# A change to a kernel

A Trainium2 kernel in raw Bass. Each change is traced through the code before it is run; then its result is given, and at the end why.

## The inputs

From the reference program:

~~~python
kernel_name = 'mk_prb_d1_jaxref_r2_1632b0'
~~~

The reference program's inputs, by name, type and shape:

~~~text
L0_attn_x: float32 [8, 1024, 512]
L0_attn_wq: float32 [512, 16, 32]
L0_attn_wk: float32 [512, 16, 32]
L0_attn_wv: float32 [512, 16, 32]
L0_attn_wo: float32 [512, 512]
L0_attn_omega: float32 [128, 32]
L0_attn_ln1_g: float32 [512]
L0_attn_ln1_b: float32 [512]
L0_attn_w1: float32 [512, 2048]
L0_attn_b1: float32 [2048]
L0_attn_w2: float32 [2048, 512]
L0_attn_b2: float32 [512]
L0_attn_ln2_g: float32 [512]
L0_attn_ln2_b: float32 [512]
L0_ffn_W_r: float32 [512, 512]
L0_ffn_W_k: float32 [512, 512]
L0_ffn_W_v: float32 [512, 512]
L0_ffn_mu_r: float32 [512]
L0_ffn_mu_k: float32 [512]
~~~

## The kernel

This version passes the check below. Parts that the changes do not touch are left out, as marked.

~~~python
import concourse.bass as bass
from concourse import mybir
from collections import namedtuple
from contextlib import ExitStack, nullcontext
FP32 = mybir.dt.float32
FP32R = mybir.dt.float32r
ALU = mybir.AluOpType
ACT = mybir.ActivationFunctionType
AX = mybir.AxisListType
P = 128
D = 512
H = 16
KD = D // H
M = 128
FF = 2048
NC = D // P
HC = P // KD
FC = FF // P
KW = KD + 2
TG = 2
GT = TG * P
W = D
KB = 1024
SBUF_START, SBUF_END = 16512, 229344
ATTEND = (("wk_hi", 8192), ("wk_lo", 8192), ("wr_hi", 8192), ("wr_lo", 8192), ("mix0_hi", 4096), ("mix0_lo", 4096),
# ... lines 26 to 33 left out
ATTEND_LATE = (("sq", 128), ("top", 128), ("below", 128), ("den", 128), ("rden", 128), ("mask", 32), ("n1_stats", 64),
               ("n1_mv", 32), ("n1_base", 32), ("n1_negmean", 32), ("n1_power", 32), ("n1_rstd", 32), ("n1_shift", 32),
               ("gain", 2048), ("offset", 2048), ("y_turned", 4096))
FFN_ALONE = (("hid0", 2048), ("hid1", 2048), ("bias2", 2048), ("gain2", 2048), ("offset2", 2048), ("bias1", 64),
             ("n2_stats", 64), ("n2_base", 32), ("n2_negmean", 32), ("n2_power", 32), ("n2_rstd", 32), ("n2_shift", 32))
FFN_LATE = (("t3_2_lo", 1024), ("t3_3_hi", 1024), ("t3_3_lo", 1024), ("t3_4_hi", 1024),
            ("t3_4_lo", 1024), ("t3_5_hi", 1024), ("t3_5_lo", 1024), ("t3_6_hi", 1024), ("t3_6_lo", 1024),
            ("t3_7_lo", 1024), ("hs", 2048))
FFN_OVER = (("wa0_hi", "wk_hi", 0), ("wa0_lo", "wk_hi", 4096), ("wb0_hi", "wk_hi", 8192), ("wb0_lo", "wk_hi", 12288),
# ... lines 43 to 58 left out
KEYS_OVER = (("wk_hi", "wk_hi", 0), ("wk_lo", "wk_lo", 0), ("wq_hi", "wr_hi", 0), ("wq_lo", "wr_lo", 0),
# ... lines 60 to 67 left out
SHARED = (("wk_hi", (P, NC, D), FP32R), ("wk_lo", (P, NC, D), FP32R), ("wr_hi", (P, NC, D), FP32R),
# ... lines 69 to 75 left out
KEYS_LATE = (("z_sum", 8192), ("z_all", 8192), ("kv_out", 2176), ("fold_rows", 128), ("z_turned", 2048), ("z_rows", 256), ("floor", 512), ("om4", 512),
             ("sq", 128), ("top", 128), ("below", 128), ("n0_stats", 64), ("n0_mv", 32), ("n0_base", 32),
             ("n0_negmean", 32), ("n0_power", 32), ("n0_rstd", 32), ("n0_shift", 32))
USCALE = float(KD) ** -0.25
FLOOR = 1e-6 * float(M) ** 0.5
EPS0, EPS1 = 1e-5, 1e-6
TERMS = ((0, 0), (0, 1), (1, 0))
class Scope:
    def __init__(self, nc, name, places=None, shared=()):
        self.nc, self.name, self.places, self.shared, self.sems = nc, name, places, shared, []
    def sbuf_tensor(self, name, shape, dt):
        if name in self.shared:
            return nullcontext(self.shared[name])
        if self.places is None:
            return self.nc.sbuf_tensor(self.name + name, shape, dt)
        return nullcontext(self.nc.alloc_sbuf_tensor_at(self.name + name, shape, dt, offset=self.places[name]))
    def psum_tensor(self, name, shape, dt):
        return self.nc.psum_tensor(self.name + name, shape, dt)
    def sem(self, name):
        self.sems.append(self.nc.alloc_semaphore(self.name + name))
        return self.sems[-1]
def end_of(nc, *scopes):
    nc.all_engine_barrier()
    nc.clear_and_free_semaphores([s for scope in scopes for s in scope.sems])
    nc.all_engine_barrier()
Early = namedtuple("Early", "scope q_loaded x_loaded mu_loaded carried diff_ready mix_full mix_hi mix_ready sums_stored")
Programs = namedtuple("Programs", "sync gpsimd scalar vector tensor scope")
def lay_out(at, *tensors):
    places = {}
    for name, size in tensors:
        places[name] = at
        at += size
    assert at <= SBUF_END
    return places, at
def tile_of(cols, t):
    return cols.rearrange("p (n t) -> p t n", t=TG)[:, t]
def load_turned(sp, dst, src, loaded):
    for b in range(HC):
        sp.dma_start(dst[b * KD:(b + 1) * KD, :, :].rearrange("p c (a n) -> p c a n", a=HC),
                     src.rearrange("(a i) (c b) n -> b i c a n", a=HC, b=HC)[b]).then_inc(loaded, 16)
class Bank:
    def __init__(self, mem, ctx, name):
        self.t = ctx.enter_context(mem.psum_tensor(name, [P, W], FP32))
        self.full = mem.sem(name + "_full")
        self.free = mem.sem(name + "_free")
BankAt = namedtuple("BankAt", "t")
class Pair:
    def __init__(self, mem, ctx, name, shape):
        self.hi = ctx.enter_context(mem.sbuf_tensor(name + "_hi", shape, FP32R))
        self.lo = ctx.enter_context(mem.sbuf_tensor(name + "_lo", shape, FP32R))
    def __getitem__(self, key):
        return (self.hi[key], self.lo[key])
def f32(ap):
    return ap.bitcast(FP32)
def wait(eng, sem, value):
    if isinstance(value, int) and value <= 0:
        return
    eng.wait_ge(sem, value)
def wait_alone(eng, sem, value, passed):
    wait(eng, sem, value)
    eng.sem_inc(passed, 1)
def product(pe, out, stationary, moving, start, stop):
    for n, (a, b) in enumerate(TERMS):
        last = pe.matmul(out, stationary[a], moving[b], start=start and n == 0,
                         stop=stop and n == len(TERMS) - 1)
    return last
def halves(bank):
    return bank.t[:, :].rearrange("p (a n) -> p a n", a=2)
def by_half(bank):
    return bank[:, :].rearrange("p (a n) -> p a n", a=2)
def by_head(bank):
    return bank[:, :].rearrange("p (h k) -> p h k", h=H)
def by_group(dram):
    return dram.rearrange("(g t p) d -> g p t d", t=TG, p=P)
def by_pairs(dram):
    return dram.rearrange("(g p t) d -> g p t d", t=TG, p=P)
def row_on_all(vector, n):
    return vector.rearrange("(a n) -> a n", a=1).broadcast_to([P, n])
def make_identity(pool, ident, made):
    pool.memset(ident[:, :], 0.0).then_inc(made, 1)
    pool.wait_ge(made, 1)
    pool.affine_select(out=ident[:, :], in_=ident[:, :], compare_op=ALU.not_equal, fill=1.0, base=0,
                       pattern=[[-1, P]], channel_multiplier=1).then_inc(made, 1)
def split_weights(mem, ctx, name, weights, stages, banks=(), ident=None):
    loaded = [mem.sem(f"{name}_loaded{s}") for s in range(len(stages))]
    turned_full = mem.sem(name + "_turned")
# ... lines 162 to 175 left out
    every = range(len(weights))
    def load(sp, part=every):
        for n in part:
            src = weights[n][0]
            if n >= ns:
                sp.wait_ge(done, through[n - ns])
            sp.dma_start(stages[n % ns], src).then_inc(loaded[n % ns], 16)
    def turn(pe, at):
        for k, (n, _, _, fill, m) in enumerate(steps):
            if k not in at:
                continue
            pe.wait_ge(loaded[n % ns], 16 * (n // ns + 1))
            if fill >= len(banks):
                pe.wait_ge(done, k - len(banks) + 1)
            for c in range(NC):
                last = pe.transpose(banks[fill % len(banks)].t[:, c * P:(c + 1) * P],
                                    stages[n % ns][:, m, c * P:(c + 1) * P], ident[:, :])
            last.then_inc(turned_full, 1)
    def hi(act, part=every, at=range(len(steps))):
        for k, (n, src, dst, fill, _) in enumerate(steps):
            if n not in part or k not in at:
                continue
            if fill is None:
                act.wait_ge(loaded[n % ns], 16 * (n // ns + 1))
            else:
                act.wait_ge(turned_full, fill + 1)
            act.activation(dst[0], src, ACT.Copy).then_inc(rounded, 1)
    def lo(dve, part=every, at=range(len(steps))):
        for k, (n, src, dst, _, _) in enumerate(steps):
            if n not in part or k not in at:
                continue
            dve.wait_ge(rounded, k + 1)
            dve.tensor_tensor(dst[1], src, f32(dst[0]), ALU.subtract).then_inc(done, 1)
    return load, turn, hi, lo, done, through
class Norm:
    def __init__(self, mem, ctx, name, eps):
        def sb(n, shape):
            return ctx.enter_context(mem.sbuf_tensor(f"{name}_{n}", shape, FP32))
# ... lines 214 to 225 left out
    def init(self, pool):
        pool.memset(self.power[:, :], -0.5).then_inc(self.root, 1)
    def reduce(self, dve, g, tiles):
        c, n = self.chain, 6
        for t in range(TG):
            dve.bn_stats(self.stats[:, t, :], tiles[t]).then_inc(c, 1)
        for t in range(TG):
            wait_alone(dve, c, g * n + 1 + t, self.passed)
            dve.bn_aggr(self.mv[:, t, :], self.stats[:, t, :]).then_inc(c, 1)
        dve.wait_ge(c, g * n + 4)
        dve.tensor_scalar(self.base[:, :], self.mv[:, :, 1], self.eps, None, ALU.add).then_inc(c, 1)
        dve.tensor_scalar(self.negmean[:, :], self.mv[:, :, 0], -1.0, None, ALU.mult).then_inc(c, 1)
    def invert(self, pool, g):
        pool.wait_ge(self.chain, g * 6 + 6)
        pool.wait_ge(self.root, g + 1)
        pool.tensor_tensor(self.rstd[:, :], self.base[:, :], self.power[:, :], ALU.pow).then_inc(self.root, 1)
        pool.wait_ge(self.root, g + 2)
        pool.tensor_tensor(self.shift[:, :], self.negmean[:, :], self.rstd[:, :], ALU.mult).then_inc(self.ready, 1)
PE_KEYS_END = (("keys", "k", 0, -1), ("keys", "k", 1, -1), ("keys", "kv", 0, -3), ("keys", "proj", 0, -2),
               ("keys", "q", 0, -1), ("keys", "q", 1, -1), ("keys", "proj", 1, -2), ("keys", "fold", 0, -3),
               ("keys", "v", 0, -1), ("keys", "v", 1, -1), ("next", "turn", 0, 0), ("keys", "kv", 0, -2),
               ("keys", "proj", 0, -1), ("next", "turn", 1, 0), ("next", "turn", 2, 0), ("next", "turn", 3, 0),
               ("next", "turn", 4, 0), ("next", "turn", 5, 0), ("keys", "fold", 0, -2), ("keys", "proj", 1, -1),
               ("next", "turn", 6, 0), ("next", "turn", 7, 0), ("next", "turn", 8, 0), ("next", "turn", 9, 0),
               ("next", "turn", 10, 0), ("next", "turn", 11, 0), ("keys", "kv", 0, -1), ("keys", "fold", 0, -1))
DVE_KEYS_END = (("keys", "v_sum", 1, -2), ("keys", "sq_q", 0, -2), ("keys", "sq_q", 1, -2), ("keys", "turn_k", 0, -1),
                ("keys", "turn_k", 1, -1), ("keys", "kv", 0, -3), ("keys", "top", 0, -2), ("keys", "sq", 0, -1),
                ("keys", "z", 0, -3), ("keys", "turn_q", 0, -1), ("keys", "top", 1, -2), ("keys", "sq", 1, -1),
                ("keys", "turn_q", 1, -1), ("keys", "sq_q", 0, -1), ("keys", "sq_q", 1, -1), ("next", "first", 0, 0),
                ("keys", "kv", 0, -2), ("keys", "top", 0, -1), ("next", "lo", 0, 0), ("next", "lo", 1, 0),
                ("next", "lo", 2, 0), ("keys", "z", 0, -2), ("next", "mixed", 0, 0), ("keys", "top", 1, -1),
# ... lines 257 to 260 left out
ACT_KEYS_END = (("keys", "k", 0, -1), ("keys", "k", 1, -1), ("keys", "exp", 0, -2), ("keys", "exp", 1, -2),
# ... lines 262 to 270 left out
POOL_KEYS_END = (("keys", "z", 0, -2), ("keys", "z", 1, -2), ("keys", "z", 2, -2), ("keys", "z", 3, -2),
# ... lines 272 to 274 left out
                 ("keys", "z", 6, -1), ("keys", "z", 7, -1))
SP_KEYS_END = (("next", "w", 0, 0), ("next", "w", 1, 0), ("next", "w", 2, 0), ("keys", "u", 0, -2),
               ("keys", "kt_out", 0, -1), ("keys", "kt_in", 0, -1), ("next", "w", 3, 0), ("next", "w", 4, 0),
               ("keys", "u", 0, -1), ("next", "x", 0, 0), ("next", "mu", 0, 0), ("next", "w", 5, 0),
               ("keys", "sums", 0, -2), ("next", "w", 6, 0), ("next", "q", 0, 0), ("next", "w", 7, 0),
               ("keys", "sums", 0, -1))
def keys_pass(nc, places, shared, early, wo, w_r, w_k, w_v, mu_r, mu_k, x, wq, wk, wv, omega, xn_d, xT_d, xt_d, kt_d, u_d, kv_d, n_batches, groups_per_batch):
    G = n_batches * groups_per_batch
    GB = groups_per_batch
    x_g, xn_g = by_pairs(x), by_pairs(xn_d)
    mem = Scope(nc, "keys_", places, {name: shared[name] for name in ("omegaT", "ident", "sq_all")})
    ctx = ExitStack()
    with ctx:
        def sb(name, shape, dt=FP32):
            return ctx.enter_context(mem.sbuf_tensor(name, shape, dt))
        def sem(name):
            return mem.sem(name)
        w = {n: Pair(mem, ctx, "w" + n, [P, NC, D]) for n in "qkv"}
        omT = sb("omegaT", [P, M])
        ident = sb("ident", [P, P])
# ... lines 295 to 321 left out
        kv_out = sb("kv_out", [P, H, KW])
        norm = Norm(mem, ctx, "n0", EPS0)
        w_next = {n: (shared[f"w{n}_hi"], shared[f"w{n}_lo"]) for n in ("k", "r", "v", "o")}
        qT_next, mix_next = shared["qT"], (shared["mix0_hi"], shared["mix0_lo"])
        xT_next, mu_next = shared["xTf"], shared["mu"]
        diff_next, mixed_next = shared["diff"], shared["mixed"]
        ring = [ctx.enter_context(mem.psum_tensor(f"ring{n}", [P, W], FP32)) for n in range(3)]
        sums = ctx.enter_context(mem.psum_tensor("sums", [P, W], FP32))
        feat = [Bank(mem, ctx, f"feat{j}") for j in range(HC)]
        k_bank, q_bank, v_bank = (ring[0], ring[1]), (ring[2], ring[0]), (ring[1], ring[2])
        sp_passed, pool_passed = sem("sp_passed"), sem("pool_passed")
        ident_made = sem("ident_made")
        omega_loaded, omega_turned = sem("omega_loaded"), sem("omega_turned")
        omega_ready = sem("omega_ready")
        x_loaded, xn_ready, xn_stored = sem("x_loaded"), sem("xn_ready"), sem("xn_stored")
        first_turned, x_split = sem("first_turned"), sem("x_split")
# ... lines 338 to 341 left out
        k_full, k_free = [sem(f"k_full{t}") for t in range(TG)], [sem(f"k_free{t}") for t in range(TG)]
# ... lines 343 to 352 left out
        sums_stored = early.sums_stored
# ... lines 354 to 374 left out
        load_next, turn_next, hi_next, lo_next, next_split, next_through = split_weights(
            mem, ctx, "w2", next_halves, next_stages, next_banks, ident)
        def matrix(n):
            return range(n * n_w // 3, (n + 1) * n_w // 3)
        def pieces(g):
            return range(NC) if g == G - 1 else range((g + 1) % GB, (g + 1) % GB + 1) if g >= GB - 1 else ()
        def pieces_before(g):
            return max(0, g - GB + 1)
        def fold_bank(g, c):
            return feat[c].t if g == G - 1 else sums
        def first_bank(n):
            return (sums, ring[2])[n]
        def rows(j):
            return slice(j * KD, (j + 1) * KD)
        PE_BODY = [("k", 0, 1), ("k", 1, 1), ("kv", 0, -1), ("proj", 0, 0), ("q", 0, 1), ("q", 1, 1), ("v", 0, 1),
                   ("proj", 1, 0), ("fold", 0, -1), ("v", 1, 1)]
        DVE_BODY = [("v_sum", 1, 0), ("sq_q", 0, 0), ("sq_q", 1, 0), ("turn_k", 0, 1), ("turn_k", 1, 1),
                    ("kv", 0, -1), ("top", 0, 0), ("sq", 0, 1), ("stats", 0, 3), ("z", 0, -1), ("split", 0, 2), ("split", 1, 2),
                    ("top", 1, 0), ("sq", 1, 1), ("v_sum", 0, 1), ("turn_q", 0, 1), ("turn_q", 1, 1), ("turn_x", 0, 3)]
        ACT_BODY = [("k", 0, 1), ("k", 1, 1), ("exp", 0, 0), ("exp", 1, 0), ("exp", 2, 0), ("exp", 3, 0),
                    ("split", 0, 2), ("split", 1, 2), ("q", 0, 1), ("q", 1, 1), ("norm", 0, 3), ("v_out", 0, 1),
                    ("fold", 0, -1), ("exp", 4, 0), ("exp", 5, 0), ("exp", 6, 0), ("exp", 7, 0), ("v_out", 1, 1)]
        POOL_BODY = [("z", 0, 0), ("z", 1, 0), ("stats", 0, 3), ("z", 2, 0), ("z", 3, 0), ("z", 4, 0), ("z", 5, 0),
                     ("z", 6, 0), ("z", 7, 0)]
        SP_BODY = [("u", 0, 0), ("xt_in", 0, 2), ("kt_out", 0, 1), ("kt_in", 0, 1), ("whole", 0, 2), ("sums", 0, -1),
                   ("x", 0, 4), ("xn", 0, 3), ("xt_out", 0, 3)]
        HEAD = [("x", 0, 0), ("stats", 0, 0), ("weights", 0, 0), ("norm", 0, 0), ("first", 0, 0), ("first", 1, 0),
# ... lines 402 to 408 left out
        def run(eng, do, order, head=HEAD):
            def body(g, b, i):
                for job, n, lead in order:
                    if isinstance(g, int) and not 0 <= g + lead < G:
                        continue
                    own_b, own_i = (i + lead) // GB, (i + lead) % GB
                    if job == "fold" and not pieces(g + lead) or job == "sums" and NC - 1 not in pieces(g + lead):
                        continue
                    do(job, n, g + lead, b + own_b if own_b else b, own_i)
            for job, n, g in head:
                do(job, n, g, 0, g)
            for g in range(G - 2):
                body(g, g // GB, g % GB)
        def last_groups(do, do_next, order):
            for where, job, n, g in order:
                if where == "next":
                    do_next(job, n)
                elif job == "fold" and not pieces(G + g) or job == "sums" and NC - 1 not in pieces(G + g):
                    continue
                else:
                    do(job, n, G + g, (G + g) // GB, (G + g) % GB)
        block = ctx.enter_context(nc.Block())
        @block.sync
        def _(sp):
            for j in range(HC):
                sp.dma_start(om4[:, j * KD:(j + 1) * KD], omega).then_inc(omega_loaded, 16)
            def do(job, n, g, b, i):
                if job == "x":
                    wait(sp, xn_ready, TG * g)
                    sp.dma_start(xin[:, :, :], x_g[g]).then_inc(x_loaded, 16)
                    if isinstance(g, int) and g == 0:
                        load_w(sp)
# ... lines 441 to 443 left out
                if job == "xt_out":
                    wait_alone(sp, x_turned, TG * g + TG, sp_passed)
                    sp.dma_start(xt_d[g], xn_turned[:, :, :, :].rearrange("p b j t -> p b (j t)")).then_inc(xt_stored, 16)
                if job == "xt_in":
                    sp.wait_ge(xt_stored, 16 * g + 16)
# ... lines 449 to 529 left out
            def do_next(job, n):
                if job == "diff":
                    pool.wait_ge(early.carried, 1)
                    pool.wait_ge(early.x_loaded, 16)
                    pool.wait_ge(u_turned, TG * G)
                    pool.tensor_tensor(diff_next[:, :, :], xT_next[:, :, 1:1 + GT], xT_next[:, :, 0:GT], ALU.subtract)\
                        .then_inc(early.diff_ready, 1)
                if job == "mix":
                    pool.wait_ge(early.mix_hi, 1)
                    pool.tensor_tensor(mix_next[1][:, :, :], mixed_next[:, :, :], f32(mix_next[0][:, :, :]), ALU.subtract)\
                        .then_inc(early.mix_ready, 1)
# ... lines 541 to 608 left out
            def do_next(job, n):
                if job == "hi":
                    for t in range(TG):
                        act.wait_ge((k_full, q_full, v_full, v_full)[n // 4][t], G)
                    hi_next(act, at=(n,))
                if job == "mix":
                    act.wait_ge(early.mix_full, 1)
                    act.activation(mix_next[0][:, :, :], mixed_next[:, :, :], ACT.Copy).then_inc(early.mix_hi, 1)
# ... lines 617 to 619 left out
        def _(dve):
# ... lines 621 to 699 left out
            def do_next(job, n):
                if job == "first":
                    for t in range(TG):
                        dve.wait_ge(sq_ready[t], G)
                    dve.memset(xT_next[:, :, 0:1], 0.0).then_inc(early.carried, 1)
                if job == "lo":
                    lo_next(dve, at=(n,))
                if job == "mixed":
                    dve.wait_ge(early.mu_loaded, 16 * 2)
                    dve.wait_ge(early.diff_ready, 1)
                    dve.wait_ge(k_turned, TG * G)
                    for c in range(NC):
                        last_mix = dve.scalar_tensor_tensor(out=mixed_next[:, c, :], in0=diff_next[:, c, :],
                                                            scalar=mu_next[:, 0, c:c + 1], in1=xT_next[:, c, 0:GT],
                                                            op0=ALU.mult, op1=ALU.add)
                    last_mix.then_inc(early.mix_full, 1)
            run(dve, do, DVE_BODY)
            last_groups(do, do_next, DVE_KEYS_END)
        @block.tensor
        def _(pe):
            pe.wait_ge(omega_loaded, 16 * HC)
            pe.wait_ge(ident_made, 2)
            pe.transpose(sums[:, 0:P], om4[:, :], ident[:, :]).then_inc(omega_turned, 1)
            pe.wait_ge(omega_ready, 1)
            def do(job, n, g, b, i):
# ... lines 725 to 731 left out
                if job in ("q", "k", "v"):
# ... lines 733 to 741 left out
                    if job == "q":
# ... lines 743 to 745 left out
                        else:
                            pe.wait_ge(k_free[0], g + 1)
                    if job == "v":
                        bank, full = v_bank[n], v_full[n]
                        pe.wait_ge((k_free[1], q_free[0])[n], g + 1)
                    for c in range(NC):
                        tile = [tile_of(part, n) for part in xT[g % 2][:, c, :]]
# ... lines 753 to 805 left out
                        last.then_inc(folded, 1)
            def do_next(job, n):
                if job == "turn":
                    if n < len(ring):
                        pe.wait_ge((q_free[1], v_free[0], v_free[1])[n], G)
                    turn_next(pe, (n,))
            run(pe, do, PE_BODY)
            last_groups(do, do_next, PE_KEYS_END)
    end_of(nc, mem)
AttendLeft = namedtuple("AttendLeft", "mix_full mix_ready carried k_full r_full out_full out_free wo_full wo_free num_full "
                        "num_free o_ready belowT_ready feat_full feat_free ka_ready "
                        "r_stored y_stored yT_stored part_stored")
def attend_pass(nc, places, shared, early, ln1_g, ln1_b, w2, xn_d, xT_d, u_d, kv_d, y_d, yT_d, r_d,
                den_d, rden_d, part_d, n_batches, groups_per_batch):
    G = n_batches * groups_per_batch
    GB = groups_per_batch
    S = GB * GT
    xn_g, y_g, r_g = by_pairs(xn_d), by_pairs(y_d), by_group(r_d)
    mem = Scope(nc, "attend_", places, shared)
    ctx = ExitStack()
    with ctx:
        def sb(name, shape, dt=FP32):
            return ctx.enter_context(mem.sbuf_tensor(name, shape, dt))
        def sem(name):
            return mem.sem(name)
        w = {n: Pair(mem, ctx, "w" + n, [P, NC, D]) for n in ("k", "r", "v", "o")}
        omT = sb("omegaT", [P, M])
        ident = sb("ident", [P, P])
# ... lines 834 to 863 left out
        part = sb("part", [P, 4, D // 2])
        part_out = [sb("part_out", [P, 3, 2, D // 2], FP32R), sb("part_last", [P, 1, 2, D // 2], FP32R)]
        turn = ctx.enter_context(mem.psum_tensor("turn", [P, W], FP32))
        feat = [Bank(mem, ctx, f"feat{j}") for j in range(HC)]
        num = Bank(mem, ctx, "num")
        num_bank = [num.t, turn]
        gated = [Bank(mem, ctx, f"gated{t}") for t in range(TG)]
        sp_passed = sem("sp_passed")
        mask_made, pick_ready = sem("mask_made"), sem("pick_ready")
        consts_loaded = sem("consts_loaded")
        q_loaded, x_loaded, xb_loaded = (early.q_loaded, sem("q_loaded1")), early.x_loaded, sem("xb_loaded")
        kv_loaded = sem("kv_loaded")
        kvz_cleared, kvz_ready = sem("kvz_cleared"), sem("kvz_ready")
        carried, diff_ready = early.carried, early.diff_ready
        mix_full, mix_hi, mix_ready = early.mix_full, early.mix_hi, early.mix_ready
        act_k2_ready, ka_hi, ka_ready = sem("act_k2_ready"), sem("ka_hi"), sem("ka_ready")
        k_full, k_free = [sem(f"k_full{n}") for n in range(2)], [sem(f"k_free{n}") for n in range(2)]
        r_full, r_free = [sem(f"r_full{n}") for n in range(2)], [sem(f"r_free{n}") for n in range(2)]
        out_full, out_free = [sem(f"out_full{n}") for n in range(2)], [sem(f"out_free{n}") for n in range(2)]
        wo_full, wo_free = [sem(f"wo_full{n}") for n in range(2)], [sem(f"wo_free{n}") for n in range(2)]
        r_stored = sem("r_stored")
        top_ready, below_chain = sem("top_ready"), sem("below_chain")
        below_turned, belowT_ready = sem("below_turned"), sem("belowT_ready")
# ... lines 887 to 894 left out
        PE_BODY = [("num", 0, -1), ("num", 1, -1), ("num", 2, -1), ("num", 3, -1), ("max", 0, 0), ("k", 0, 0),
                   ("max", 1, 0), ("k", 1, 0), ("r", 0, 0), ("below", 0, 0), ("feat", 0, 0), ("r", 1, 0), ("out", 0, 0),
                   ("feat", 1, 0), ("out", 1, 0), ("wo", 0, -1), ("wo", 1, -1)]
        DVE_BODY = [("top", 0, 0), ("top", 1, 0), ("recip", 0, -1), ("below", 0, 0), ("mix", 0, 1), ("exp", 0, 0),
                    ("o", 0, -1), ("out", 0, 0), ("turn_y", 0, -2), ("hi", 1, 0), ("out", 1, 0), ("mix", 1, 1), ("wo", 0, -1),
                    ("wo", 1, -1), ("stats", 0, -1), ("part_lo", 0, 0)]
        ACT_BODY = [("num", 0, -1), ("num", 1, -1), ("num", 2, -1), ("num", 3, -1), ("norm", 0, -2), ("k", 0, 0),
                    ("k", 1, 0), ("below", 0, 0), ("kv", 0, 0), ("r", 0, 0), ("exp", 0, 0), ("mix", 0, 1), ("r", 1, 0),
                    ("oT", 0, -1), ("exp", 1, 0), ("mix", 1, 1), ("part_hi", 0, 0)]
        POOL_BODY = [("diff", 0, 1), ("k", 0, 0), ("k", 1, 0), ("norm", 0, -2), ("mix", 0, 1), ("oT", 0, -1),
                     ("stats", 0, -1), ("mix", 1, 1),
                   ("part_sums", 0, 0)]
        SP_BODY = [("load_x", 0, 1), ("q", 0, 1), ("den_store", 0, -1), ("den_load", 0, -1), ("rden_store", 0, -1),
# ... lines 908 to 910 left out
        HEAD = [("mix", 1)]
        OF_BATCH = {"kv": 0, "part_load": 0, "part_sums": 0, "part_hi": 1, "part_lo": 2, "part_store": 3}
        def run(eng, do, order):
            def body(g, b, i):
                for job, n, lead in order:
                    if isinstance(g, int) and not 0 <= g + lead < G:
                        continue
                    if job in OF_BATCH and i != OF_BATCH[job]:
                        continue
                    do(job, n, g + lead, b, (i + lead) % GB)
            for job, n in HEAD:
                do(job, n, 0, 0, 0)
            for g in range(G - 1):
                body(g, g // GB, g % GB)
        def load_kv(sp, b):
            sp.wait_ge(early.sums_stored, 16 * b + 16)
            sp.dma_start(kv_in[:, :, :, :].rearrange("p c j k -> p (c j k)"), kv_d[b]).then_inc(kv_loaded, 16)
        def sync(sp):
            load_kv(sp, 0)
# ... lines 930 to 932 left out
            def do(job, n, g, b, i):
# ... lines 934 to 937 left out
                if job == "load_x":
                    wait_alone(sp, carried, g + 1, sp_passed)
                    sp.dma_start(xT[:, :, 1:1 + GT], xT_d[g]).then_inc(x_loaded, 16)
                if job == "kv":
                    wait_alone(sp, kvz_ready, 2 * b + 2, sp_passed)
                    if not (isinstance(b, int) and b == n_batches - 1):
                        load_kv(sp, b + 1)
                if job == "part_load":
                    wait_alone(sp, part_ready, 2 * b, sp_passed)
                    sp.dma_start(part[:, :, :].rearrange("p (a d) k -> p a (d k)", a=2),
                                 w2.rearrange("(n a p) k -> n p a k", a=2, p=P)[b]).then_inc(part_loaded, 16)
                if job == "part_store":
                    wait_alone(sp, part_ready, 2 * b + 2, sp_passed)
                    for at, src in zip((slice(0, 3), slice(3, 4)), part_out):
                        sp.dma_start(part_d[b][:, at, :, :], f32(src[:, :, :, :])).then_inc(part_stored, 16)
                if job == "den_store":
                    wait_alone(sp, num.free, NC * g + NC, sp_passed)
                    sp.dma_start(den_d[g], raw[0:P:KD, :, GT:2 * GT]).then_inc(den_stored, 16)
                if job == "den_load":
                    wait_alone(sp, den_stored, 16 * g + 16, sp_passed)
# ... lines 958 to 983 left out
                if job == "store_yT":
                    wait_alone(sp, y_turns, TG * g + TG, sp_passed)
                    sp.dma_start(yT_d[g], y_turned[:, :, :, :].rearrange("p b j t -> p b (j t)")).then_inc(yT_stored, 16)
            run(sp, do, SP_BODY)
            return do
        def gpsimd(pool):
# ... lines 990 to 996 left out
            def do(job, n, g, b, i):
                if job == "diff":
                    pool.wait_ge(x_loaded, 16 * g + 16)
                    pool.wait_ge(carried, g + 1)
                    wait(pool, mix_full, 2 * g)
                    pool.tensor_tensor(diff[:, :, :], xT[:, :, 1:1 + GT], xT[:, :, 0:GT], ALU.subtract)\
                        .then_inc(diff_ready, 1)
# ... lines 1004 to 1034 left out
            def exps(cc, j, g):
                act.wait_ge(feat[j].full, 4 * g + 3 + cc)
                act.activation(feat[j].t[:, :], feat[j].t[:, :], ACT.Exp).then_inc(e_ready[j], 1)
# ... lines 1038 to 1096 left out
        def vector(dve):
            def do(job, n, g, b, i):
                if job == "mix":
# ... lines 1100 to 1106 left out
                    if n == 1 and i == GB - 1:
                        dve.wait_ge(mix_full, 2 * g + 2)
                        dve.memset(xT[:, :, 0:1], 0.0).then_inc(carried, 1)
                    elif n == 1:
                        dve.wait_ge(mix_full, 2 * g + 2)
                        dve.tensor_copy(xT[:, :, 0:1], xT[:, :, GT:GT + 1]).then_inc(carried, 1)
                if job == "top":
                    for j in range(HC):
# ... lines 1115 to 1171 left out
        def tensor(pe):
            def rows(j):
                return slice(j * KD, (j + 1) * KD)
            def do(job, n, g, b, i):
                if job == "max":
                    pe.wait_ge(q_loaded[g % 2], 64 * (g // 2) + 64)
                    for c in range(NC):
                        for j in range(HC):
# ... lines 1180 to 1224 left out
                    pe.wait_ge(oT_ready, g + 1)
                    pe.wait_ge(out_free[n], min(g + 2, G) if isinstance(g, int) else g + 2)
                    for c in range(NC):
                        last = product(pe, gated[n].t[:, :], [tile_of(part, n) for part in oT[:, c, :]], w["o"][:, c, :],
                                       start=c == 0, stop=c == NC - 1)
                    last.then_inc(wo_full[n], 1)
                if job == "k":
                    pe.wait_ge(mix_ready, 2 * g + 1)
                    wait(pe, out_free[n], g)
                    wait(pe, wo_free[n], g - 1)
                    for a in range(2):
                        at = 2 * n + a
                        for c in range(NC):
                            last = product(pe, gated[n].t[:, a * GT:(a + 1) * GT], w["k"][:, c, at * P:(at + 1) * P],
                                           mix[0][:, c, :], start=c == 0, stop=c == NC - 1)
                    last.then_inc(k_full[n], 1)
                if job == "r":
                    pe.wait_ge(mix_ready, 2 * g + 2)
                    pe.wait_ge(k_free[n], g + 1)
                    for c in range(NC):
                        last = product(pe, gated[n].t[:, :], mix[1][:, c, n * P:(n + 1) * P], w["r"][:, c, :],
# ... lines 1246 to 1256 left out
        left = AttendLeft(mix_full, mix_ready, carried, k_full[1], r_full[1], out_full[1], out_free, wo_full[1], wo_free,
                          num.full, num.free, o_ready, belowT_ready,
                          [f.full for f in feat], [f.free for f in feat], ka_ready, r_stored, y_stored, yT_stored, part_stored)
        return Programs(sync, gpsimd, scalar, vector, tensor, mem), left, ident
def feed_forward_pass(nc, places, left, ident, x, w1, b1, w2, b2, ln2_g, ln2_b, y_d, yT_d, r_d, part_d, out, n_groups):
    G = n_groups
    x_g, y_g, r_g, out_g = by_group(x), by_group(y_d), by_group(r_d), by_group(out)
    NH = FC // 2
    HB = 4
    NQ = 3
    Q = D // 2
    mem = Scope(nc, "ffn_", places)
    ctx = ExitStack()
    with ctx:
        def sb(name, shape, dt=FP32):
            return ctx.enter_context(mem.sbuf_tensor(name, shape, dt))
        def sem(name):
            return mem.sem(name)
# ... lines 1275 to 1318 left out
        def stage(k):
            return stages[k % len(stages)].rearrange("p (c n) -> p c n", c=pieces[k][2])
# ... lines 1321 to 1323 left out
        PE_BODY = [("w1", 1, 0), ("w1", 2, 0), ("w2", 0, 0), ("w1", 3, 0), ("w2", 1, 0), ("w1", 4, 0), ("w2", 2, 0),
                   ("w1", 5, 0), ("w2", 3, 0), ("w1", 6, 0), ("w2", 4, 0), ("w1", 7, 0), ("w2", 5, 0),
                   ("w2", 6, 0), ("w1", 0, 1), ("w2", 7, 0)]
        ACT_BODY = [("w1", 1, 0), ("hs", 1, 0), ("w1", 2, 0), ("end", 0, -1), ("hs", 2, 0), ("w1", 3, 0), ("hs", 3, 0),
                    ("w1", 4, 0), ("hs", 4, 0), ("w1", 5, 0), ("hs", 5, 0), ("w1", 6, 0), ("hs", 6, 0), ("turn", 0, 1),
                    ("w1", 7, 0), ("hs", 7, 0), ("w1", 0, 1), ("hs", 0, 1)]
        DVE_BODY = [("w1", 1, 0), ("hs", 1, 0), ("stats", 0, -1), ("w1", 2, 0), ("hs", 2, 0), ("w1", 3, 0), ("hs", 3, 0),
# ... lines 1331 to 1333 left out
        POOL_BODY = [("end", 0, 0)]
        SP_BODY = [("t", 2, 0), ("t", 3, 0), ("t", 4, 0), ("end", 0, -1), ("base", 0, 0), ("t", 5, 0), ("t", 6, 0),
                   ("t", 7, 0), ("y", 0, 1), ("t", 0, 1), ("t", 1, 1)]
        def run(eng, do, order, head=()):
            for job, n, g in head:
                do(job, n, g)
            for g in range(1, G):
                for job, n, lead in order:
                    if g + lead < G:
                        do(job, n, g + lead)
        def step(g, n):
            return NH * (g - 1) + n
        def bank_use(g, n):
            return n // HB if g == 0 else NH // HB + NH // 2 * (g - 1) + n // 2
        def room(n):
            return ((left.k_full, G), (left.r_full, G), (left.r_full, G), (left.out_full, G), (left.num_full, NC * G),
                    (left.num_full, NC * G), (left.wo_full, G), (left.wo_full, G))[n]
# ... lines 1351 to 1413 left out
            def rest():
                run(sp, do, SP_BODY)
                do("end", 0, G - 1)
# ... lines 1417 to 1439 left out
            def rest():
                run(pool, do, POOL_BODY)
# ... lines 1442 to 1514 left out
            def rest():
                run(act, do, ACT_BODY, (("w1", 0, 1), ("hs", 0, 1)))
                do("end", 0, G - 1)
# ... lines 1518 to 1616 left out
            def rest():
                run(dve, do, DVE_BODY, (("w1", 0, 1), ("hs", 0, 1)))
                do("stats", 0, G - 1)
            return do, rest
        def tensor(pe):
            def do(job, n, g):
                if job == "w1":
# ... lines 1624 to 1626 left out
                    if g == 0:
                        pe.wait_ge(w_split, 2 * n + 1)
                        if n < HB:
                            pe.wait_ge(left.feat_free[n], 4 * G)
                    wait(pe, bank.free, bank_use(g, n))
                    for a in range(2):
                        for c in range(NC):
                            last = product(pe, bank.t[:, a * GT:(a + 1) * GT], wa[n][:, c, a * P:(a + 1) * P],
                                           yT[:, c, :], start=c == 0, stop=c == NC - 1)
                    last.then_inc(bank.full, 1)
                if job == "w2" and g == 0:
                    pe.wait_ge(h_ready[n % HB], n // HB + 1)
                    pe.wait_ge(w_split, 2 * n + 2)
                    for t in range(TG):
                        if n == 0:
                            pe.wait_ge(left.belowT_ready, G)
                            pe.wait_ge(left.num_free, NC * G)
                        for a in range(2):
                            last = product(pe, result[t].t[:, :], hT[n % HB][:, a, t * P:(t + 1) * P],
# ... lines 1646 to 1675 left out
            def rest():
                run(pe, do, PE_BODY, (("w1", 0, 1),))
            return do, rest
        return Programs(sync, gpsimd, scalar, vector, tensor, mem), y_loaded, stored
PE_CROSSING = (("attend", "num", 0, -2), ("attend", "num", 1, -2), ("attend", "num", 2, -2), ("attend", "num", 3, -2),
# ... lines 1681 to 1690 left out
DVE_CROSSING = (("attend", "top", 0, -1), ("attend", "top", 1, -1), ("attend", "recip", 0, -2),
# ... lines 1692 to 1700 left out
ACT_CROSSING = (("attend", "num", 0, -2), ("attend", "num", 1, -2), ("attend", "num", 2, -2), ("attend", "num", 3, -2),
# ... lines 1702 to 1710 left out
POOL_CROSSING = (("attend", "norm", 0, -3), ("attend", "k", 0, -1), ("attend", "k", 1, -1), ("attend", "oT", 0, -2),
                 ("attend", "stats", 0, -2), ("attend", "norm", 0, -2), ("attend", "oT", 0, -1),
                 ("ffn", "base", 0, 0), ("attend", "stats", 0, -1), ("attend", "norm", 0, -1), ("ffn", "end", 0, 0))
SP_CROSSING = (("attend", "part_store", 0, -1), ("attend", "den_store", 0, -2), ("attend", "xb", 0, -2), ("attend", "den_load", 0, -2),
# ... lines 1715 to 1724 left out
def performer_and_gated_block(nc, x, wq, wk, wv, wo, omega, ln1_g, ln1_b, w1, b1, w2, b2, ln2_g, ln2_b,
                              w_r, w_k, w_v, mu_r, mu_k, out):
    B, S, _ = x.shape
    n_groups = B * S // GT
    rows = [B * S, D]
    x_rows = x.rearrange("b s d -> (b s) d")
    out_rows = out.rearrange("b s d -> (b s) d")
    xn_d = nc.dram_tensor("xn_d", rows, FP32, kind="Internal").ap()
    xT_d = nc.dram_tensor("xT_d", [n_groups, P, NC, GT], FP32, kind="Internal").ap()
    xt_d = nc.dram_tensor("xt_d", [n_groups, P, H, KD * TG], FP32, kind="Internal").ap()
    kt_d = nc.dram_tensor("kt_d", [n_groups, P, H, KD * TG], FP32, kind="Internal").ap()
    u_d = nc.dram_tensor("u_d", [n_groups, P, H, KD * TG], FP32, kind="Internal").ap()
    y_d = nc.dram_tensor("y_d", rows, FP32, kind="Internal").ap()
    yT_d = nc.dram_tensor("yT_d", [n_groups, P, H, KD * TG], FP32, kind="Internal").ap()
    r_d = nc.dram_tensor("r_d", rows, FP32, kind="Internal").ap()
    kv_d = nc.dram_tensor("kv_d", [B, P, H * KW], FP32, kind="Internal").ap()
    places, alone = lay_out(SBUF_START, *ATTEND)
    keys_places, _ = lay_out(alone, *KEYS_LATE)
# ... lines 1743 to 1746 left out
    for name, over, at in KEYS_OVER:
        keys_places[name] = places[over] + at
    scope = Scope(nc, "early_")
    early = Early(scope, *[scope.sem(name) for name in Early._fields[1:]])
    shared = {name: nc.alloc_sbuf_tensor_at("shared_" + name, list(shape), dt, offset=places[name])
              for name, shape, dt in SHARED}
    keys_pass(nc, keys_places, shared, early, wo, w_r, w_k, w_v, mu_r, mu_k, x_rows, wq, wk, wv, omega, xn_d, xT_d, xt_d, kt_d, u_d,
              kv_d, B, S // GT)
    den_d = nc.dram_tensor("den_d", [n_groups, HC, NC, GT], FP32, kind="Internal").ap()
    rden_d = nc.dram_tensor("rden_d", [n_groups, HC, NC, GT], FP32, kind="Internal").ap()
    part_d = nc.dram_tensor("part_d", [FC // 2, P, 4, 2, D // 2], FP32, kind="Internal").ap()
    attend, left, ident = attend_pass(nc, places, shared, early, ln1_g, ln1_b, w2, xn_d, xT_d, u_d, kv_d, y_d, yT_d, r_d, den_d,
                                      rden_d, part_d, B, S // GT)
    for name, over, at in FFN_OVER:
        ffn_places[name] = places[over] + at
    ffn, y_loaded, stored = feed_forward_pass(
        nc, ffn_places, left, ident, x_rows, w1, b1, w2, b2, ln2_g, ln2_b, y_d, yT_d, r_d, part_d, out_rows, n_groups)
    def crossing(eng, attend_do, ffn_do, order):
        for where, job, n, g in order:
            if where == "attend":
                attend_do(job, n, n_groups + g, B - 1, S // GT + g)
            else:
                ffn_do(job, n, g)
    with nc.Block() as block:
        @block.sync
        def _(sp):
            attend_do, (ffn_do, ffn_rest) = attend.sync(sp), ffn.sync(sp)
            crossing(sp, attend_do, ffn_do, SP_CROSSING)
            ffn_rest()
            sp.wait_ge(y_loaded, 16 * n_groups)
            sp.wait_ge(stored, 16 * n_groups + 16)
        @block.gpsimd
        def _(pool):
            attend_do, (ffn_do, ffn_rest) = attend.gpsimd(pool), ffn.gpsimd(pool)
            crossing(pool, attend_do, ffn_do, POOL_CROSSING)
            ffn_rest()
        @block.scalar
        def _(act):
            attend_do, (ffn_do, ffn_rest) = attend.scalar(act), ffn.scalar(act)
            crossing(act, attend_do, ffn_do, ACT_CROSSING)
            ffn_rest()
        @block.vector
        def _(dve):
            attend_do, (ffn_do, ffn_rest) = attend.vector(dve), ffn.vector(dve)
            crossing(dve, attend_do, ffn_do, DVE_CROSSING)
            ffn_rest()
        @block.tensor
        def _(pe):
            attend_do, (ffn_do, ffn_rest) = attend.tensor(pe), ffn.tensor(pe)
            crossing(pe, attend_do, ffn_do, PE_CROSSING)
            ffn_rest()
    end_of(nc, attend.scope, ffn.scope, early.scope)
_INS = ['L0_attn_x', 'L0_attn_wq', 'L0_attn_wk', 'L0_attn_wv', 'L0_attn_wo', 'L0_attn_omega', 'L0_attn_ln1_g',
        'L0_attn_ln1_b', 'L0_attn_w1', 'L0_attn_b1', 'L0_attn_w2', 'L0_attn_b2', 'L0_attn_ln2_g', 'L0_attn_ln2_b',
        'L0_ffn_W_r', 'L0_ffn_W_k', 'L0_ffn_W_v', 'L0_ffn_mu_r', 'L0_ffn_mu_k']
_OUTS = [((8, 1024, 512), 'float32')]
def kernel(**inputs):
# ... lines 1804 to 1809 left out
    for name in _INS:
        a = _np.ascontiguousarray(inputs[name])
        arrays[f"in_{name}_dram"] = a
        args.append(nc.dram_tensor(f"in_{name}_dram", a.shape, _mybir.dt.from_np(a.dtype), kind="ExternalInput").ap())
    for i, (shape, dtype) in enumerate(_OUTS):
        dt = _mybir.dt.from_np(_np.dtype(dtype))
        args.append(nc.dram_tensor(f"out_{i}_dram", shape, dt, kind="ExternalOutput").ap())
# ... lines 1817 to 1821 left out
~~~

## The check

Each version is built for the chip and then run in the instruction-level simulator with its race detector on. The run must end, and the outputs must be finite and agree with the reference within bounds. A version can fail by a data race, a semaphore race, a deadlock, NaN or inf, wrong values, a read of memory that it has not written, or a refusal by the build. The simulator fills memory that was never written with NaN and refuses most reads of bytes that still belong to an earlier tile.

## Change 1, to the kernel above

~~~diff
--- before.py
+++ after.py
@@ -98,7 +98,7 @@
     nc.all_engine_barrier()
     nc.clear_and_free_semaphores([s for scope in scopes for s in scope.sems])
     nc.all_engine_barrier()
-Early = namedtuple("Early", "scope q_loaded x_loaded mu_loaded carried diff_ready mix_full mix_hi mix_ready sums_stored")
+Early = namedtuple("Early", "scope q_loaded x_loaded mu_loaded carried diff_ready mix_full mix_hi mix_ready sums_stored k_full0 k_full1")
 Programs = namedtuple("Programs", "sync gpsimd scalar vector tensor scope")
 def lay_out(at, *tensors):
     places = {}
@@ -247,7 +247,7 @@
                ("keys", "proj", 0, -1), ("next", "turn", 1, 0), ("next", "turn", 2, 0), ("next", "turn", 3, 0),
                ("next", "turn", 4, 0), ("next", "turn", 5, 0), ("keys", "fold", 0, -2), ("keys", "proj", 1, -1),
                ("next", "turn", 6, 0), ("next", "turn", 7, 0), ("next", "turn", 8, 0), ("next", "turn", 9, 0),
-               ("next", "turn", 10, 0), ("next", "turn", 11, 0), ("keys", "kv", 0, -1), ("keys", "fold", 0, -1))
+               ("next", "turn", 10, 0), ("next", "turn", 11, 0), ("keys", "kv", 0, -1), ("next", "k", 0, 0), ("next", "k", 1, 0), ("keys", "fold", 0, -1))
 DVE_KEYS_END = (("keys", "v_sum", 1, -2), ("keys", "sq_q", 0, -2), ("keys", "sq_q", 1, -2), ("keys", "turn_k", 0, -1),
                 ("keys", "turn_k", 1, -1), ("keys", "kv", 0, -3), ("keys", "top", 0, -2), ("keys", "sq", 0, -1),
                 ("keys", "z", 0, -3), ("keys", "turn_q", 0, -1), ("keys", "top", 1, -2), ("keys", "sq", 1, -1),
@@ -325,9 +325,10 @@
         qT_next, mix_next = shared["qT"], (shared["mix0_hi"], shared["mix0_lo"])
         xT_next, mu_next = shared["xTf"], shared["mu"]
         diff_next, mixed_next = shared["diff"], shared["mixed"]
-        ring = [ctx.enter_context(mem.psum_tensor(f"ring{n}", [P, W], FP32)) for n in range(3)]
         sums = ctx.enter_context(mem.psum_tensor("sums", [P, W], FP32))
         feat = [Bank(mem, ctx, f"feat{j}") for j in range(HC)]
+        ring_last = ctx.enter_context(mem.psum_tensor("ring2", [P, W], FP32))
+        ring = [ctx.enter_context(mem.psum_tensor(f"ring{n}", [P, W], FP32)) for n in range(2)] + [ring_last]
         k_bank, q_bank, v_bank = (ring[0], ring[1]), (ring[2], ring[0]), (ring[1], ring[2])
         sp_passed, pool_passed = sem("sp_passed"), sem("pool_passed")
         ident_made = sem("ident_made")
@@ -809,6 +810,16 @@
                     if n < len(ring):
                         pe.wait_ge((q_free[1], v_free[0], v_free[1])[n], G)
                     turn_next(pe, (n,))
+                if job == "k":
+                    pe.wait_ge(early.mix_ready, 1)
+                    pe.wait_ge(next_split, 10 + n)
+                    for a in range(2):
+                        at = 2 * n + a
+                        for c in range(NC):
+                            last = product(pe, ring[n][:, a * GT:(a + 1) * GT],
+                                           [part[:, c, at * P:(at + 1) * P] for part in w_next["k"]],
+                                           [part[:, c, :] for part in mix_next], start=c == 0, stop=c == NC - 1)
+                    last.then_inc((early.k_full0, early.k_full1)[n], 1)
             run(pe, do, PE_BODY)
             last_groups(do, do_next, PE_KEYS_END)
     end_of(nc, mem)
@@ -877,7 +888,7 @@
         carried, diff_ready = early.carried, early.diff_ready
         mix_full, mix_hi, mix_ready = early.mix_full, early.mix_hi, early.mix_ready
         act_k2_ready, ka_hi, ka_ready = sem("act_k2_ready"), sem("ka_hi"), sem("ka_ready")
-        k_full, k_free = [sem(f"k_full{n}") for n in range(2)], [sem(f"k_free{n}") for n in range(2)]
+        k_full, k_free = [early.k_full0, early.k_full1], [sem(f"k_free{n}") for n in range(2)]
         r_full, r_free = [sem(f"r_full{n}") for n in range(2)], [sem(f"r_free{n}") for n in range(2)]
         out_full, out_free = [sem(f"out_full{n}") for n in range(2)], [sem(f"out_free{n}") for n in range(2)]
         wo_full, wo_free = [sem(f"wo_full{n}") for n in range(2)], [sem(f"wo_free{n}") for n in range(2)]
@@ -1228,7 +1239,7 @@
                         last = product(pe, gated[n].t[:, :], [tile_of(part, n) for part in oT[:, c, :]], w["o"][:, c, :],
                                        start=c == 0, stop=c == NC - 1)
                     last.then_inc(wo_full[n], 1)
-                if job == "k":
+                if job == "k" and g > 0:
                     pe.wait_ge(mix_ready, 2 * g + 1)
                     wait(pe, out_free[n], g)
                     wait(pe, wo_free[n], g - 1)
~~~

### Trace

1. The diff, hunk by hunk.
 - `Early` gains the fields `k_full0` and `k_full1`, so two semaphores are added in the `early_` scope.
 - `PE_KEYS_END` gains `("next", "k", 0, 0), ("next", "k", 1, 0)` between `kv -1` and `fold -1`.
 - The PSUM order in `keys_pass` becomes `sums`, `feat0..3`, `ring2`, `ring0`, `ring1`. The list `ring` keeps its indices.
 - PE `do_next` gains job `k`: it waits on `early.mix_ready` and `next_split`, and runs products of `w_next["k"]` with `mix_next` into `ring[n]`.
 - `attend_pass` takes `k_full` from `early`.
 - The attend PE job `k` runs only for `g > 0`.

2. PSUM places. Each tensor is `[P, W]` FP32 with W = 512, so 2048 bytes, which is one bank. The keys pass formerly had ring0, ring1, ring2 = banks 0, 1, 2, `sums` = 3, feat = 4 to 7. In allocation order it now has `sums` = 0, feat = 1 to 4, ring2 = 5, ring0 = 6, ring1 = 7. The attend pass allocates `turn` = 0, feat = 1 to 4, `num` = 5, gated0 = 6, gated1 = 7. These make eight banks in each pass, which is all of PSUM, so no omitted line can add another. ring0 therefore coincides with gated0 and ring1 with gated1, provided banks are handed out in order from the same start after `ctx` closes. The count stays at eight, so space is unchanged.

3. Does the reorder confuse a bank inside the keys pass? `ring` is `[ring0, ring1] + [ring_last]`, so `ring[2]` is still ring2. `k_bank`, `q_bank`, `v_bank` and `first_bank` index the list and are logically unchanged. Users of different logical banks are still on different physical banks. Closed by the list expression.

4. Is ring0 free when `("next","k",0)` writes it? The earlier users are `k_bank[0]`, `q_bank[1]` and the turns. Turn 0 already waits on `q_free[1]` at G, turn 1 on `v_free[0]`, turn 2 on `v_free[1]`. After that the turns rotate by `fill % len(banks)`. The definition of `next_banks` is left out; the test `n < len(ring)` with one free semaphore per ring entry fits three banks. With three, fills 0, 3, 6, 9 use ring0 and 1, 4, 7, 10 use ring1.
 - The last turn into ring0 is 9. Its readers are `hi`, which increments `rounded`, and `lo`, which waits on `rounded` at k + 1 and then increments `done`.
 - `pe.wait_ge(next_split, 10 + n)` gives 10 for n = 0, meaning steps 0 to 9 are through `lo`, and 11 for n = 1, meaning step 10 as well.
 - Step 11 reads ring2, which the new job does not write.
 
 These are exactly the last readers of each bank, so no reader is overtaken on that reading.

5. Are the weights written? ACT `do_next("hi")` waits on `(k_full, q_full, v_full, v_full)[n // 4]`, which places steps 0 to 3 over the old keys `wk` bytes, hence into the next `wk`. A `done` of 10 covers both halves of steps 0 to 3. `rounded` and `done` step one per piece on in-order queues. The stationary slices use `at` = 0, 1 for n = 0 and 2, 3 for n = 1, columns 0 to 511 of D = 512. Within range.

6. Is the mix written? Pool `mix` subtracts into `mix_next[1]` and increments `early.mix_ready` after waiting on `mix_hi`, which ACT raises after writing `mix_next[0]`. So `mix_ready >= 1` covers both halves. The removed attend job waited on `mix_ready` at 2·0 + 1 = 1, the same value. The attend HEAD contains only `("mix", 1)`, so mix 0 of group 0 is indeed the keys pass's.

7. Could the PE now wait for something that itself waits for `fold -1`? PE `fold -1` follows the new jobs.
 - Steps 9 and 10 of `hi` need turns 9 and 10, both issued before `kv -1`.
 - DVE `mixed` is printed before `("keys","top",1,-1)`.
 - Pool ends with z 6 and z 7 of group -1, so its mix comes before them.
 - Parts of the ACT and DVE orders are left out, so whether ACT `fold -1` could stand ahead of `hi` 9 or 10 is not visible. Its result feeds only the last `sums` store among the printed orders.
 
 No cycle appears in the printed lines.

8. Operands and accumulation. The products are three FP32R matmuls per c into `ring[n][:, a*GT:(a+1)*GT]`, 256 columns, first `start` at c = 0. The two groups in one bank follow each other: a = 0 is complete before a = 1 starts. The Trainium skill's PSUM page says a first matmul clears the bits of the bank, not its data, so the finished half survives. `last` belongs to the final a = 1 matmul, and that skill's TensorE page says matmuls complete in program order, so one increment covers both halves.

9. Semaphore counts. `k_full0` gets 1 in the keys pass, then one for each of groups 1 to G - 1, total G. `room` in the feed-forward pass asks for `(left.k_full, G)`, which is still met. `end_of(nc, mem)` clears only the keys scope; the early scope is cleared at the end of the kernel, behind a barrier. Both fields get semaphores through `Early._fields[1:]`. The sole incrementing engine is PE throughout, so no mixed increment arises.

10. What waits did the skipped attend block carry? `wait(pe, out_free[n], 0)` and `wait(pe, wo_free[n], -1)` return at once at g = 0. `mix_ready` at 1 moved along. The attend `r` job at g = 0 waits on `mix_ready` at 2 and `k_free[n]` at 1, so it does not write gated before ACT and its partners release it. A later overwrite of mix 0 can find `k_full` at 1 already, rightly, since the reads ended before the barrier.

11. Who writes gated0 and gated1 under that name before their first read? Nobody: group 0's data was written as `keys_ring0` and `keys_ring1`, then read as `attend_gated0` and `attend_gated1`. SBUF handovers use one handle through `shared`; this one relies on address identity. Is that refused? The bytes were written, all 512 columns and 128 partitions, and the barrier in `end_of` orders them. Closing `ctx` issues no visible instruction on the bank, and these are raw tensors without a tile release. By address the data is present, in matching column halves.

12. Does anything write banks 6 or 7 between the barrier and that read? `max` and `feat` use the feat banks, `num` is skipped for group -1, and `out` comes after `r`. Nothing printed does.

13. Forecast: a pass is more likely than not. The riskiest new access is the read of gated0 and gated1 as data left by ring0 and ring1, closed by the reordered allocation in step 2 and the barrier. The remaining risk is a refusal over the changed owner, then a cycle in the unseen ACT order.

Verdict before the run: it passes the check (chance of passing: 69 in 100).

### Result

The version read memory that it had not written, or went out of bounds.

~~~text
RuntimeError: Attempt to read data for psum tensor attend_gated0 (id: 15) accessed memory that's potentially conflicting with
  - keys_ring0 (line 331, 
~~~

## Trying a fix

Step 11 named this fault and dismissed it. attend_gated0, id 15, is the reader; keys_ring0, allocated on line 331 of the failing version, owns the bytes. Both are bank 6, but equal addresses are not one handle. gated1 and ring1 have the same slip, so both need shared handles.

~~~diff
--- before.py
+++ after.py
@@ -91,4 +91,6 @@
         return nullcontext(self.nc.alloc_sbuf_tensor_at(self.name + name, shape, dt, offset=self.places[name]))
     def psum_tensor(self, name, shape, dt):
+        if "psum_" + name in self.shared:
+            return nullcontext(self.shared["psum_" + name])
         return self.nc.psum_tensor(self.name + name, shape, dt)
     def sem(self, name):
@@ -283,5 +285,7 @@
     GB = groups_per_batch
     x_g, xn_g = by_pairs(x), by_pairs(xn_d)
-    mem = Scope(nc, "keys_", places, {name: shared[name] for name in ("omegaT", "ident", "sq_all")})
+    mem = Scope(nc, "keys_", places, {name: shared[name] for name in (
+        "omegaT", "ident", "sq_all", "psum_sums", "psum_feat0", "psum_feat1", "psum_feat2", "psum_feat3",
+        "psum_ring0", "psum_ring1", "psum_ring2")})
     ctx = ExitStack()
     with ctx:
@@ -1762,4 +1766,9 @@
     shared = {name: nc.alloc_sbuf_tensor_at("shared_" + name, list(shape), dt, offset=places[name])
               for name, shape, dt in SHARED}
+    banks = ExitStack()
+    for name, in_keys in (("turn", "sums"), ("feat0", "feat0"), ("feat1", "feat1"), ("feat2", "feat2"),
+                          ("feat3", "feat3"), ("num", "ring2"), ("gated0", "ring0"), ("gated1", "ring1")):
+        bank = banks.enter_context(nc.psum_tensor("shared_psum_" + name, [P, W], FP32))
+        shared["psum_" + name] = shared["psum_" + in_keys] = bank
     keys_pass(nc, keys_places, shared, early, wo, w_r, w_k, w_v, mu_r, mu_k, x_rows, wq, wk, wv, omega, xn_d, xT_d, xt_d, kt_d, u_d,
               kv_d, B, S // GT)
@@ -1769,4 +1778,5 @@
     attend, left, ident = attend_pass(nc, places, shared, early, ln1_g, ln1_b, w2, xn_d, xT_d, u_d, kv_d, y_d, yT_d, r_d, den_d,
                                       rden_d, part_d, B, S // GT)
+    banks.close()
     for name, over, at in FFN_OVER:
         ffn_places[name] = places[over] + at
~~~

Group 0 is now written and read through one handle per bank. All eight banks are opened once in the attend order and closed before the feed-forward pass, so its places and the total of eight stay unchanged. The attend programs already used their handles after closing. The message came from an attend read, so the keys pass had probably run without a cycle. What remains is a name clash or a later fault that this refusal hid. Chance of passing: 84 in 100.

The patched version passed the check.

The run confirms that one handle per bank ends the refusal and that no second fault was hidden; it was not run on a chip. Bank places, waits and instructions stay those of the failing version on the printed lines, so the program does the same work as before, and the patch only quiets the check over ownership. The message names only `attend_gated0`. Opening `turn`, the feat banks and `num` first keeps `gated0` and `gated1` at banks 6 and 7. The cost is that in every shared bank a stale read by attend of data from the keys pass is no longer refused.

## Why change 1 failed

The rule comes from the check's text: most reads of bytes that still belong to an earlier tile are refused, and the run shows that this holds for raw PSUM tensors. Before the change, attend's PE job `k` wrote `gated[n]` at g = 0 first, which protected the read.

The Trainium skill's PSUM page says the `has_written` bits belong to physical PSUM, so tensors that alias a bank share them. With equal addresses and the barriers in `end_of`, a chip should, on the printed lines, read the intended data; the refusal comes from the checker. Not run on a chip.

The trace in hindsight. Step 11 went wrong. It put the right question, "Who writes gated0 and gated1 under that name before their first read? Nobody", and then closed it with "By address the data is present". That answers whether the bytes were written, not to whom they belong. The step assumed that raw tensors "without a tile release" escape the ownership rule; the check's text makes no such exception.

The printed code pointed the other way. On the printed lines, SBUF data that the keys pass leaves for attend goes through one handle in `shared`, which `sbuf_tensor` returns by `if name in self.shared:`. The failing version's `psum_tensor` had no such branch and prefixed the pass name, giving two tensors on one bank. Step 13 repeated the false closure, calling the read "closed by the reordered allocation in step 2 and the barrier", which settle address and order but not ownership. It kept "a refusal over the changed owner" as a remaining risk but ranked it below a pass.

The bank arithmetic of step 2 agrees with the pair in the message. The waits in steps 4 to 6 and the counts in step 9 agree with the printed lines, though steps 4 and 5 rest on a reading of `next_banks` and the split order, which are left out. The patched version keeps the bank places and these waits and passed in the simulator. The trace named no second fault.

To carry over. When a change moves a write to an earlier pass and leaves the read in a later one, check that both use the same tensor handle. An equal bank address and a barrier do not satisfy a checker that tracks which tensor owns the bytes.
